# A change to a kernel

A Trainium2 kernel in raw Bass. Each change is traced through the code before it is run; then its result is given, and at the end why.

## The inputs

From the reference program:

~~~python
kernel_name = 'mk_xattn_seq_d2_seqx_r2_9c2c71'
~~~

The reference program's inputs, by name, type and shape:

~~~text
x: float32 [2, 1024, 512]
ctx_1024: float32 [2, 2048, 512]
mask_1x1xSxS_ik0: int32 [1, 1, 1024, 1024]
L0_xattn_Wq: float32 [512, 512]
L0_xattn_bq: float32 [512]
L0_xattn_Wk: float32 [512, 512]
L0_xattn_bk: float32 [512]
L0_xattn_Wv: float32 [512, 512]
L0_xattn_bv: float32 [512]
L0_xattn_Wo: float32 [512, 512]
L0_xattn_bo: float32 [512]
L0_xattn_W1: float32 [512, 2048]
L0_xattn_b1: float32 [2048]
L0_xattn_W2: float32 [2048, 512]
L0_xattn_b2: float32 [512]
L1_xattn_sa_qw: float32 [512, 512]
L1_xattn_sa_qb: float32 [512]
L1_xattn_sa_kw: float32 [512, 512]
L1_xattn_sa_kb: float32 [512]
L1_xattn_sa_vw: float32 [512, 512]
L1_xattn_sa_vb: float32 [512]
L1_xattn_sa_ow: float32 [512, 512]
L1_xattn_sa_ob: float32 [512]
L1_xattn_ca_qw: float32 [512, 512]
L1_xattn_ca_qb: float32 [512]
L1_xattn_ca_kw: float32 [512, 512]
L1_xattn_ca_kb: float32 [512]
L1_xattn_ca_vw: float32 [512, 512]
L1_xattn_ca_vb: float32 [512]
L1_xattn_ca_ow: float32 [512, 512]
L1_xattn_ca_ob: float32 [512]
L1_xattn_w1: float32 [512, 2048]
L1_xattn_b1: float32 [2048]
L1_xattn_w2: float32 [2048, 512]
L1_xattn_b2: float32 [512]
L1_xattn_g1: float32 [512]
L1_xattn_be1: float32 [512]
L1_xattn_g2: float32 [512]
L1_xattn_be2: float32 [512]
L1_xattn_g3: float32 [512]
L1_xattn_be3: float32 [512]
~~~

## The kernel

This version passes the check below. Parts that the changes do not touch are left out, as marked.

~~~python
from contextlib import ExitStack
import concourse.bass as bass
from concourse import mybir
F32 = mybir.dt.float32
F32R = mybir.dt.float32r
BF16 = mybir.dt.bfloat16
I32 = mybir.dt.int32
ALU = mybir.AluOpType
ACT = mybir.ActivationFunctionType
AX = mybir.AxisListType
P = 128
D = 512
KT = D // P
HEADS = 16
HD = D // HEADS
B = 2
SQ = 1024
CH = 512
RT = CH // P
UNITS = B * HEADS
# ... lines 21 to 24 left out
def ds(start, size):
    return bass.ds(start, size)
class Core:
# ... lines 28 to 34 left out
    def sbuf(self, name, shape, dtype=F32):
        return self.stack.enter_context(self.nc.sbuf_tensor(f"{self.tag}_{name}", shape, dtype))
    def psum(self, name, shape, dtype=F32):
        return self.stack.enter_context(self.nc.psum_tensor(f"{self.tag}_{name}", shape, dtype))
    def sem(self, name):
        self.sems.append(self.nc.alloc_semaphore(f"{self.tag}_{name}"))
        return self.sems[-1]
def row_bias(vector, parts=P):
# ... lines 43 to 58 left out
def project(nc, const, tag, src, chunks_per_batch, mats):
    CB = chunks_per_batch
# ... lines 61 to 64 left out
    with ExitStack() as stack:
        core = Core(nc, stack, tag)
# ... lines 67 to 94 left out
        def _(sp):
# ... lines 96 to 106 left out
            def load(c):
                sp.dma_start(x[:, c % 2], src[c * CH:(c + 1) * CH, :].rearrange("(r p) d -> p r d", p=P)).then_inc(
                    x_loaded[c % 2], 16)
# ... lines 110 to 133 left out
        def _(pe):
            with pe.Fori(0, B) as b:
                for j in range(CB):
                    c = b * CB + j
                    pe.wait_ge(x_loaded[j % 2], b * (CB // 2 * 16) + 16 * (j // 2 + 1))
                    for k in range(KT):
                        pe.wait_ge(x_done, c * KT + k + 1)
                        for r in range(RT):
                            turn = nc.tensor.transpose(ps_x[:, k % 2, r * P:(r + 1) * P],
# ... lines 143 to 145 left out
                    for m, mat in enumerate(mats):
                        pe.wait_ge(w_done, m + 1)
                        for g in range(4):
# ... lines 149 to 151 left out
                            for k in range(KT):
# ... lines 153 to 159 left out
                                for i, (stationary, moving) in enumerate(pairs):
                                    mm = nc.tensor.matmul(out, stationary, moving, start=(k == 0 and i == 0),
# ... lines 162 to 164 left out
        def _(act):
            for m in range(M):
                act.wait_ge(w_loaded[m], 32)
                nc.scalar.activation(w_hi[:, m], w_stage[:, m], ACT.Copy).then_inc(w_split, 1)
            with act.Fori(0, B) as b:
                for j in range(CB):
                    c = b * CB + j
                    for k in range(KT):
                        act.wait_ge(x_turned, c * KT + k + 1)
                        nc.scalar.activation(xT_hi[:, k, :], ps_x[:, k % 2, :], ACT.Copy).then_inc(x_hi_done, 1)
                    for i, m in enumerate(T_MATS):
                        for g in range(4):
                            act.wait_ge(y_ready, c * GROUPS + m * 4 + g + 1)
                            act.wait_ge(t_stored[g], c * (len(T_MATS) * 32) + (i + 1) * 32 - 16)
                            nc.scalar.activation(t_hi[:, g, :], ps_y[:, g, :], ACT.Identity,
                                                 bias=b_col[:, m, g:g + 1]).then_inc(t_hi_done, 1)
        @block.vector
        def _(dve):
            dve.sem_inc(x_done, 2)
            dve.sem_inc(y_done, 4)
# ... lines 185 to 187 left out
            with dve.Fori(0, B) as b:
                for j in range(CB):
                    c = b * CB + j
                    for k in range(KT):
                        dve.wait_ge(x_hi_done, c * KT + k + 1)
                        nc.vector.tensor_tensor(xT_lo[:, k, :], ps_x[:, k % 2, :], xT_hi[:, k, :].bitcast(F32),
                                                ALU.subtract).then_inc(x_done, 1)
                    for m, mat in enumerate(mats):
                        for g in range(4):
                            if mat[0] == "T":
                                dve.wait_ge(t_hi_done, c * TG + T_MATS.index(m) * 4 + g + 1)
                                nc.vector.scalar_tensor_tensor(out=t_lo[:, g, :], in0=ps_y[:, g, :], scalar=b_col[:, m, g:g + 1],
                                                               in1=t_hi[:, g, :].bitcast(F32), op0=ALU.add,
                                                               op1=ALU.subtract).then_inc(y_done, 1)
                            else:
                                v = V_MATS.index(m)
                                dve.wait_ge(y_ready, c * GROUPS + m * 4 + g + 1)
                                if g == 0:
                                    dve.wait_ge(v_stored[v], 16 * (c + 1))
# ... lines 207 to 246 stand in the diff
        q_live = core.sem("q_live")
        s_ready = core.sem("s_ready")
        s_done = core.sem("s_done")
        top_chain = core.sem("top_chain")
        parts_done = core.sem("parts_done")
        row_ready = core.sem("row_ready")
# ... lines 253 to 344 stand in the diff
                    if mask:
# ... lines 346 to 429 stand in the diff
                dve.wait_ge(top_chain, at + 2)
                nc.vector.tensor_tensor(rest[:, 0], top[:], parts[:, :, 0], ALU.subtract).then_inc(top_chain, 1)
                dve.wait_ge(top_chain, at + 3)
                nc.vector.tensor_copy(parts[:, :, 1], rest[:, 0]).then_inc(top_chain, 1)
                dve.wait_ge(top_chain, at + 4)
# ... lines 435 to 477 stand in the diff
        self.rows_ready, self.per_chunk, self.credit = rows_ready, per_chunk, credit
        self.g_row = core.sbuf("g_row", [P, D])
        self.s_row = core.sbuf("s_row", [P, D])
        self.stats = core.sbuf("stats", [P, RT, 6])
        self.mv = core.sbuf("mv", [P, RT, 2])
        self.eps = core.sbuf("eps", [P, 1])
        self.pace = core.sbuf("pace", [P, 8])
        self.std = core.sbuf("std", [P, RT])
        self.rstd = core.sbuf("rstd", [P, RT])
        self.loaded = core.sem("norm_loaded")
# ... lines 488 to 494 left out
        self.done = core.sem("norm_done")
    def sync_start(self, sp):
        sp.dma_start(self.g_row[:], row_bias(self.gain)).then_inc(self.loaded, 16)
        sp.dma_start(self.s_row[:], row_bias(self.shift)).then_inc(self.loaded, 16)
# ... lines 499 to 502 left out
    def vector(self, dve, y, c):
# ... lines 504 to 508 left out
        nc.vector.memset(self.pace[:], 0.0)
# ... lines 510 to 512 left out
        nc.vector.reciprocal(self.rstd[:], self.std[:]).then_inc(self.rstd_done, 1)
        dve.wait_ge(self.rstd_done, c + 1)
        for r in range(RT):
            nc.vector.tensor_scalar(y[:, r, :], y[:, r, :], self.mv[:, r, 0:1], self.rstd[:, r:r + 1], ALU.subtract,
                                    ALU.mult).then_inc(self.centred, 1)
    def scalar(self, act, c):
        act.wait_ge(self.var_done, c * RT + RT)
        self.nc.scalar.activation(self.std[:], self.mv[:, :, 1], ACT.Sqrt, bias=self.eps[:, 0:1]).then_inc(self.std_done, 1)
    def pool(self, pool, y, c):
        pool.wait_ge(self.loaded, 32)
        for r in range(RT):
            pool.wait_ge(self.centred, c * RT + r + 1)
# ... lines 525 to 531 stand in the diff
        w_stage = core.sbuf("w_stage", [P, KT, D])
        w_hi = core.sbuf("w_hi", [P, KT, D], F32R)
# ... lines 534 to 539 stand in the diff
        ps_y = core.psum("ps_y", [P, 8, CH])
        w_loaded = core.sem("w_loaded")
        b_loaded = core.sem("b_loaded")
        w_hi_done = core.sem("w_hi_done")
# ... lines 544 to 549 stand in the diff
        y_ready = core.sem("y_ready")
        y_done = core.sem("y_done")
        stored = [core.sem(f"stored{s}") for s in range(2)]
        row_norm = RowNorm(nc, core, *norm, y_done, RT, 8) if norm else None
# ... lines 554 to 567 stand in the diff
                        y_loaded[j], 16)
        @block.tensor
        def _(pe):
            with pe.Fori(0, B) as b:
                for j in range(CB):
                    c = b * CB + j
                    pe.wait_ge(w_done, 1)
                    pe.wait_ge(o_done, c + 1)
                    for r in range(RT):
                        pe.wait_ge(y_done, c * RT + r + 1)
                        rows = slice(r * P, (r + 1) * P)
                        for k in range(KT):
                            for i, (stationary, moving) in enumerate(((o_hi[:, j, k, rows], w_hi[:, k, :]),
                                                                      (o_hi[:, j, k, rows], w_lo[:, k, :]),
                                                                      (o_lo[:, j, k, rows], w_hi[:, k, :]))):
                                mm = nc.tensor.matmul(ps_y[:, j * RT + r, :], stationary, moving, start=(k == 0 and i == 0),
                                                      stop=(k == KT - 1 and i == 2))
                        mm.then_inc(y_ready, 1)
        @block.scalar
        def _(act):
            act.wait_ge(w_loaded, 16)
            nc.scalar.activation(w_hi[:], w_stage[:], ACT.Copy).then_inc(w_hi_done, 1)
            if norm:
# ... lines 591 to 597 stand in the diff
                        row_norm.scalar(act, b * CB + j)
        @block.vector
        def _(dve):
# ... lines 601 to 609 stand in the diff
                for j in range(CB):
                    c = b * CB + j
                    dve.wait_ge(biased, c + 1)
                    for r in range(RT):
                        dve.wait_ge(y_ready, c * RT + r + 1)
                        nc.vector.tensor_tensor(y[:, j, r, :], ps_y[:, j * RT + r, :], y[:, j, r, :], ALU.add).then_inc(y_done, 1)
                    if norm:
                        row_norm.vector(dve, y[:, j], c)
        @block.gpsimd
        def _(pool):
            pool.wait_ge(b_loaded, 16)
            with pool.Fori(0, B) as b:
                for j in range(CB):
                    pool.wait_ge(y_loaded[j], (b + 1) * 16)
                    nc.gpsimd.tensor_tensor(y[:, j], y[:, j], b_row[:].unsqueeze(1).broadcast_to([P, RT, D]), ALU.add).then_inc(
                        biased, 1)
                for j in range(CB):
                    c = b * CB + j
                    if norm:
                        row_norm.pool(pool, y[:, j], c)
                        pool.wait_ge(row_norm.done, (c + 1) * RT)
                    else:
                        pool.wait_ge(y_done, (c + 1) * RT + 8)
                    pool.dma_start(out[ds(pool.snap(c * CH), CH), :].rearrange("(r p) d -> p r d", p=P), y[:, j]).then_inc(stored[j], 16)
            for j in range(CB):
                pool.wait_ge(stored[j], B * 16)
def feed_forward(nc, const, tag, src, w1, b1, w2, b2, function, norm, out):
    CB = SQ // CH
    F = w1.shape[1]
    FT = F // P
    WP = 4
    HR = 3
    with ExitStack() as stack:
        core = Core(nc, stack, tag)
        w_stage = core.sbuf("w_stage", [P, 2, F])
        w1_hi = core.sbuf("w1_hi", [P, KT, F], F32R)
        w1_lo = core.sbuf("w1_lo", [P, KT, F], F32R)
        w2_hi = core.sbuf("w2_hi", [P, FT, D], F32R)
        w2_lo = core.sbuf("w2_lo", [P, FT, D], F32R)
        b1_col = core.sbuf("b1_col", [P, FT])
        b2_row = core.sbuf("b2_row", [P, D])
        y = core.sbuf("y", [P, 2, RT, D])
# ... lines 652 to 674 left out
        stored = [core.sem(f"stored{s}") for s in range(2)]
# ... lines 676 to 689 left out
        def _(sp):
# ... lines 691 to 695 left out
            def load_rows(b, j):
                row = (b * CB + j) * CH
# ... lines 698 to 701 left out
            for n in range(NP):
                if n >= 2:
                    sp.wait_ge(w_done, n - 1)
                at, _, _ = piece(n)
                to = w_stage[:, n % 2, :] if n < WP else w_stage[:, n % 2, :].rearrange("p (k d) -> p k d", d=D)
# ... lines 707 to 712 left out
        def _(pe):
            with pe.Fori(0, B) as b:
                for j in range(CB):
                    c = b * CB + j
                    pe.wait_ge(x_loaded[j], (b + 1) * 16)
                    for k in range(KT):
                        pe.wait_ge(x_done, c * KT + k + 1)
                        for r in range(RT):
                            turn = nc.tensor.transpose(ps_x[:, k % 2, r * P:(r + 1) * P], y[:, j, r, k * P:(k + 1) * P],
# ... lines 722 to 724 left out
                    def hidden(t):
# ... lines 726 to 728 left out
                        for k in range(KT):
                            for i, (stationary, moving) in enumerate(((w1_hi[:, k, cols], xT_hi[:, k, :]),
                                                                      (w1_lo[:, k, cols], xT_hi[:, k, :]),
                                                                      (w1_hi[:, k, cols], xT_lo[:, k, :]))):
                                mm = nc.tensor.matmul(ps_h[:, t % 2, :], stationary, moving, start=(k == 0 and i == 0),
# ... lines 734 to 809 left out
        def _(pool):
# ... lines 811 to 826 left out
def prepare_mask(nc, const, tag, mask, neg_out, negT_out, live_out):
    T = SQ // P
    with ExitStack() as stack:
        core = Core(nc, stack, tag)
        m_in = core.sbuf("m_in", [P, T, SQ], I32)
        off = core.sbuf("off", [P, T, SQ], BF16)
        neg = core.sbuf("neg", [P, T, SQ], BF16)
        negT = core.sbuf("negT", [P, T, SQ], BF16)
        all_off = core.sbuf("all_off", [P, T])
        live = core.sbuf("live", [P, T], BF16)
# ... lines 837 to 840 left out
        loaded = core.sem("loaded")
# ... lines 842 to 849 left out
        stored = core.sem("stored")
        block = stack.enter_context(nc.Block())
        @block.sync
        def _(sp):
# ... lines 854 to 862 left out
        def _(dve):
# ... lines 864 to 871 left out
            nc.vector.tensor_scalar(weight[:], all_off[:], 1.0, -NEG, ALU.add, ALU.mult).then_inc(live_done, 1)
            dve.wait_ge(live_done, 2)
            for t in range(T):
                nc.vector.tensor_scalar(neg[:, t, :], off[:, t, :], weight[:, t:t + 1], None, ALU.mult).then_inc(neg_done, 1)
        @block.tensor
        def _(pe):
            pe.wait_ge(live_done, 1)
            for t in range(T):
                mm = nc.tensor.matmul(ps_l[:, t, :], live[:, t:t + 1].broadcast_to([P, P]), const["identb"][:],
                                      start=True, stop=True)
            mm.then_inc(rows_ready, 1)
            pe.wait_ge(neg_done, T)
            for k in range(T):
                pe.wait_ge(negT_done, k + 1)
                for t in range(T):
                    turn = nc.tensor.transpose(ps_n[:, k % 4, t * P:(t + 1) * P], neg[:, t, k * P:(k + 1) * P],
                                               const["identb"][:])
                turn.then_inc(neg_turned, 1)
        @block.scalar
        def _(act):
            act.sem_inc(negT_done, 4)
            act.wait_ge(rows_ready, 1)
            nc.scalar.activation(live_row[:], ps_l[:], ACT.Copy).then_inc(rows_done, 1)
            for k in range(T):
                act.wait_ge(neg_turned, k + 1)
                nc.scalar.activation(negT[:, k, :], ps_n[:, k % 4, :], ACT.Copy).then_inc(negT_done, 1)
_INS = ["x", "ctx_1024", "mask_1x1xSxS_ik0"] + [f"L0_xattn_{n}" for n in
        ("Wq", "bq", "Wk", "bk", "Wv", "bv", "Wo", "bo", "W1", "b1", "W2", "b2")] + [f"L1_xattn_{n}" for n in
        ("sa_qw", "sa_qb", "sa_kw", "sa_kb", "sa_vw", "sa_vb", "sa_ow", "sa_ob", "ca_qw", "ca_qb", "ca_kw", "ca_kb",
         "ca_vw", "ca_vb", "ca_ow", "ca_ob", "w1", "b1", "w2", "b2", "g1", "be1", "g2", "be2", "g3", "be3")]
def build_program(nc, ins, out):
    x = ins["x"].rearrange("b s d -> (b s) d")
    context = ins["ctx_1024"].rearrange("b s d -> (b s) d")
    mask = ins["mask_1x1xSxS_ik0"].rearrange("a b q k -> (a b q) k")
# ... lines 906 to 908 left out
    SC = ins["ctx_1024"].shape[1]
    def dram(name, shape, dtype=F32):
        return nc.dram_tensor(name, shape, dtype).ap()
    def keys(name, s):
        return dram(f"{name}_hi", (B * D, s)), dram(f"{name}_lo", (B * D, s))
    k0, k2, k1 = keys("k0", SC), keys("k2", SC), keys("k1", SQ)
# ... lines 915 to 921 stand in the diff
    live = dram("live", (P, SQ))
    with ExitStack() as stack:
        const = {
            "ident": stack.enter_context(nc.sbuf_tensor("ident", [P, P], F32)),
            "identb": stack.enter_context(nc.sbuf_tensor("identb", [P, P], BF16)),
            "ones": stack.enter_context(nc.sbuf_tensor("ones", [P, HD], F32)),
        }
        make_identities(nc, const)
# ... lines 930 to 946 stand in the diff
    import concourse.bacc as _bacc
    from concourse import mybir as _mybir
    from concourse.bass_utils import run_bass_kernel_spmd as _run
    nc = _bacc.Bacc("TRN2", target_bir_lowering=False, num_devices=1)
    arrays, aps = {}, {}
    for name in _INS:
        a = _np.ascontiguousarray(inputs[name])
        arrays[f"in_{name}"] = a
        aps[name] = nc.dram_tensor(f"in_{name}", a.shape, _mybir.dt.from_np(a.dtype), kind="ExternalInput").ap()
    shape = tuple(inputs["x"].shape)
    out = nc.dram_tensor("out_rows", shape, F32, kind="ExternalOutput").ap()
# ... lines 958 to 960 left out
~~~

## The check

Each version is built for the chip and then run in the instruction-level simulator with its race detector on. The run must end, and the outputs must be finite and agree with the reference within bounds. A version can fail by a data race, a semaphore race, a deadlock, NaN or inf, wrong values, a read of memory that it has not written, or a refusal by the build. The simulator fills memory that was never written with NaN and refuses most reads of bytes that still belong to an earlier tile. The race detector takes semaphore waits and drains, with what follows from them, as order. Queue order serves between TensorE's matmuls and transposes, except in the row-tile case below; on another engine it does not order a compute instruction's write after an earlier compute instruction's read, whatever the distance. It also counts as data races, when nothing orders them, two engines on one PSUM bank and 32-partition quadrant, reads included; two matmuls from different row tiles of one tiling mode into one bank and quadrant; and two Pool instructions in which different Q7 cores both read or both write the same 16 partitions, the cores being counted from each operand's start partition. A wait on an engine's compute instruction covers its earlier compute instructions. Most reads of SBUF or PSUM bytes last written under another tensor's name are refused, padding included.

## Change 1, to the kernel above

~~~diff
--- before.py
+++ after.py
@@ -207,40 +207,57 @@
                                 nc.vector.tensor_tensor(v_out[:, v, :, g, :], ps_y[:, g, :].rearrange("p (h d) -> p h d", h=HEADS),
                                                         b_row[:, m, :].rearrange("p (h d) -> p h d", h=HEADS),
                                                         ALU.add).then_inc(y_done, 1)
-def attention(nc, const, tag, k_hi, k_lo, q_hi, q_lo, values, outT, mask=None):
+def attention(nc, const, tag, k_hi, k_lo, q_hi, q_lo, values, outT, sums, mask=None):
     S = k_hi.shape[1]
     KB = S // P
     QB = SQ // P
     HALVES = S // 1024
     NS = QB * HALVES
     SLOTS = 4
-    PR = 4
+    PR = 8
+    PAIRS = KB // 2
+    PAIR_SLOTS = 4
+    BLOCKS = KB // 4
     ROWS = 3 * HD + 3
-    AHEAD = ([1, 1, 2] * 4 + [0] * 4) if KB == 16 else [2, 1, 2, 1, 2, 0, 0, 0]
-    TURN = (13, 14) if KB == 16 else (6, 7)
-    assert sum(AHEAD) == NS and len(AHEAD) == KB
+    LEAD = 4
+    AHEAD = [1, 1, 0, 2] * BLOCKS
+    TURN = NS - LEAD + 1
+    assert sum(AHEAD) == NS and NS == KB
     LOADS = 7 * 16
+    LAST = UNITS - 1
+    LOOPS = UNITS // SLOTS - 1
+    uses, step_uses = [], []
+    for k in range(KB):
+        now = [("tile", n) for n in range(sum(AHEAD[:k]), sum(AHEAD[:k + 1]))] + ([("turn", 0)] if k == TURN else [])
+        step_uses.append([(len(uses) + x, use) for x, use in enumerate(now)])
+        uses += now
+    assert len(uses) == NS + 1 and all(kind == "tile" for kind, _ in uses[-2:])
+    PROLOGUE = NS + 1 + LEAD
     with ExitStack() as stack:
         core = Core(nc, stack, tag)
         k_st = core.sbuf("k_st", [P, SLOTS, S], F32R)
         q_st = core.sbuf("q_st", [P, SLOTS, SQ], F32R)
         v_sb = core.sbuf("v_sb", [P, SLOTS, KB, HD])
         prob = core.sbuf("prob", [P, PR, SQ])
-        mx = core.sbuf("mx", [P, NS])
+        pair = core.sbuf("pair", [P, PAIR_SLOTS, SQ])
+        mx = core.sbuf("mx", [P, 2, NS])
         top = core.sbuf("top", [P, QB])
         rest = core.sbuf("rest", [P, 2, QB])
         parts = core.sbuf("parts", [P, QB, 3], BF16)
-        recip = core.sbuf("recip", [P, 2, CH])
+        o_odd = core.sbuf("o_odd", [P, CH])
+        d_odd = core.sbuf("d_odd", [P, CH])
         o_sb = core.sbuf("o_sb", [P, 2, CH])
+        d_sb = core.sbuf("d_sb", [P, 2, CH])
         if mask:
             neg = core.sbuf("neg", [P, QB, S], BF16)
             negT = core.sbuf("negT", [P, KB, SQ], BF16)
             live = core.sbuf("live", [P, SQ])
             junk = core.sbuf("junk", [P, NS, S], BF16)
-            pace = core.sbuf("pace", [P, 8])
+            pace = core.sbuf("pace", [P, NS])
         ps_s = core.psum("ps_s", [P, 2, 2, CH])
         ps_t = core.psum("ps_t", [P, 2, CH])
-        ps_o = core.psum("ps_o", [P, 2, CH])
+        ps_o = core.psum("ps_o", [P, CH])
+        ps_d = core.psum("ps_d", [P, CH])
         loaded = [core.sem(f"loaded{s}") for s in range(SLOTS)]
         mask_loaded = core.sem("mask_loaded")
         minus_ones = core.sem("minus_ones")
@@ -253,92 +270,125 @@
         row_done = core.sem("row_done")
         t_ready = core.sem("t_ready")
         exp_done = core.sem("exp_done")
-        pv_done = core.sem("pv_done")
-        recip_done = core.sem("recip_done")
-        o_done = core.sem("o_done")
+        pair_done = core.sem("pair_done")
+        v_done = core.sem("v_done")
+        d_done = core.sem("d_done")
+        o_half = core.sem("o_half")
+        d_half = core.sem("d_half")
+        o_out = core.sem("o_out")
+        d_out = core.sem("d_out")
         stored = [core.sem(f"stored{s}") for s in range(2)]
         block = stack.enter_context(nc.Block())
+        def stream(i, s, n):
+            return i * (SLOTS * NS) + (s * NS + n)
         @block.sync
         def _(sp):
-            def load(u, slot, row, free=None):
+            def load(u, row, slot):
                 rows = ds(row, HD)
-                if free is not None:
-                    sp.wait_ge(pv_done, free)
                 for part, at in ((k_hi, 0), (k_lo, 1), (k_hi, 2)):
                     sp.dma_start(k_st[at * HD:(at + 1) * HD, slot, :].bitcast(F32), part[rows, :]).then_inc(loaded[slot], 16)
                 for part, at in ((q_hi, 0), (q_hi, 1), (q_lo, 2)):
                     sp.dma_start(q_st[at * HD:(at + 1) * HD, slot, :].bitcast(F32), part[rows, :]).then_inc(loaded[slot], 16)
                 sp.dma_start(v_sb[:, slot].rearrange("p k d -> p (k d)"),
                              values[ds(u, 1)].rearrange("u p f -> (u p) f")).then_inc(loaded[slot], 16)
-            def store(row, slot, ready):
-                sp.wait_ge(o_done, ready)
+            def store(u, row, slot, i, s):
+                sp.wait_ge(o_out, i * SLOTS + (s + 1 + 1))
+                sp.wait_ge(d_out, i * SLOTS + (s + 1 + 1))
                 for half in range(2):
-                    sp.dma_start(outT[ds(row, HD), half * CH:(half + 1) * CH],
-                                 o_sb[half * HD:(half + 1) * HD, slot % 2, :]).then_inc(stored[slot % 2], 16)
+                    queries = slice(half * CH, (half + 1) * CH)
+                    sp.dma_start(outT[ds(row, HD), queries], o_sb[half * HD:(half + 1) * HD, slot % 2, :]).then_inc(
+                        stored[slot % 2], 16)
+                    sp.dma_start(sums[ds(u, 1), queries], d_sb[half * HD:half * HD + 1, slot % 2, :]).then_inc(
+                        stored[slot % 2], 16)
             for slot in range(2):
-                sp.sem_inc(stored[slot], 32)
+                sp.sem_inc(stored[slot], 64)
             for slot in range(SLOTS):
-                load(slot, slot, slot * HD)
+                load(slot, slot * HD, slot)
                 if mask and slot == 0:
                     sp.dma_start(live[:], mask[2]).then_inc(mask_loaded, 16)
                     sp.dma_start(neg[:], mask[0]).then_inc(mask_loaded, 16)
                     sp.dma_start(negT[:], mask[1]).then_inc(mask_loaded, 16)
-            with sp.Fori(0, UNITS // SLOTS - 1) as i:
+            with sp.Fori(0, LOOPS) as i:
                 for slot in range(SLOTS):
-                    u = sp.snap(i * SLOTS + slot + SLOTS)
-                    row = sp.snap((i * SLOTS + slot + SLOTS) * HD)
-                    done = sp.snap((i * SLOTS + slot) * HD)
-                    load(u, slot, row, PR + (i * SLOTS + slot + 1) * KB)
-                    store(done, slot, i * SLOTS + slot + 1 + 2)
-            last = UNITS // SLOTS - 1
+                    u_out, row_out = sp.snap(i * SLOTS + slot), sp.snap((i * SLOTS + slot) * HD)
+                    u_in, row_in = sp.snap(i * SLOTS + slot + SLOTS), sp.snap((i * SLOTS + slot + SLOTS) * HD)
+                    sp.wait_ge(v_done, i * (SLOTS * PAIRS) + ((slot + 1) * PAIRS + PR // 2))
+                    load(u_in, row_in, slot)
+                    store(u_out, row_out, slot, i, slot)
             for slot in range(SLOTS):
-                store((last * SLOTS + slot) * HD, slot, last * SLOTS + slot + 1 + 2)
+                u = LOOPS * SLOTS + slot
+                store(u, u * HD, slot, LOOPS, slot)
             for slot in range(2):
-                sp.wait_ge(stored[slot], 32 + UNITS // 2 * 32)
+                sp.wait_ge(stored[slot], 64 + UNITS // 2 * 64)
         @block.gpsimd
         def _(pool):
-            def wipe(i, slot):
-                pool.wait_ge(loaded[slot], (i + 1) * LOADS)
+            def wipe(i, s):
+                slot = s % SLOTS
+                pool.wait_ge(loaded[slot], (i + s // SLOTS + 1) * LOADS)
                 nc.gpsimd.tensor_tensor(q_st[0:3 * HD, slot, :], q_st[0:3 * HD, slot, :].bitcast(F32), live[0:3 * HD, :],
                                         ALU.mult).then_inc(q_live, 1)
+            def add_pairs(i, s):
+                for p in range(PAIRS):
+                    pool.wait_ge(exp_done, i * (SLOTS * KB) + (s * KB + 2 * p + 2 + 1))
+                    if p % 2 == 0:
+                        pool.wait_ge(d_done, i * (SLOTS * BLOCKS) + (s * BLOCKS + p // 2 + 1))
+                    nc.gpsimd.tensor_tensor(pair[:, p % PAIR_SLOTS, :], prob[:, 2 * p % PR, :], prob[:, (2 * p + 1) % PR, :],
+                                            ALU.add).then_inc(pair_done, 1)
+            def unit(i, s):
+                if mask and not (isinstance(i, int) and i * SLOTS + s + 2 > LAST):
+                    wipe(i, s + 2)
+                add_pairs(i, s)
+            pool.sem_inc(pair_done, PR // 2)
             if mask:
                 pool.wait_ge(mask_loaded, 48)
-                for slot in range(SLOTS):
-                    wipe(0, slot)
-                with pool.Fori(0, UNITS // SLOTS - 1) as i:
-                    for slot in range(SLOTS):
-                        wipe(i + 1, slot)
+                wipe(0, 0)
+                wipe(0, 1)
+            unit(0, 0)
+            with pool.Fori(0, LOOPS) as i:
+                for s in range(1, SLOTS + 1):
+                    unit(i, s)
+            for s in range(1, SLOTS):
+                unit(LOOPS, s)
         @block.tensor
         def _(pe):
-            def first_pass(i, slot, n):
-                qb, half = n // HALVES, n % HALVES
+            def first_pass(at, i, s, n):
+                slot, qb, half = s % SLOTS, n // HALVES, n % HALVES
                 if n == 0:
-                    pe.wait_ge(loaded[slot], (i + 1) * LOADS)
+                    pe.wait_ge(loaded[slot], (i + (s // SLOTS + 1)) * LOADS)
                     if mask:
-                        pe.wait_ge(q_live, i * SLOTS + slot + 1)
-                pe.wait_ge(s_done, i * (SLOTS * NS) + slot * NS + n + 1)
+                        pe.wait_ge(q_live, i * SLOTS + (s + 1))
                 for j in range(2):
-                    mm = nc.tensor.matmul(ps_s[:, n % 2, j, :], q_st[0:3 * HD, slot, qb * P:(qb + 1) * P],
+                    mm = nc.tensor.matmul(ps_s[:, at, j, :], q_st[0:3 * HD, slot, qb * P:(qb + 1) * P],
                                           k_st[0:3 * HD, slot, half * 1024 + j * CH:half * 1024 + (j + 1) * CH],
                                           start=True, stop=True)
                 mm.then_inc(s_ready, 1)
-            def turn_maxima(i, slot, half):
-                if half == 0:
-                    pe.wait_ge(parts_done, i * SLOTS + slot + 1)
-                    pe.wait_ge(o_done, i * SLOTS + slot + 1)
-                else:
-                    pe.wait_ge(row_done, i * (2 * SLOTS) + 2 * slot + 1)
-                for q in range(QB // 2):
-                    mm = nc.tensor.matmul(ps_o[0:3, slot % 2, q * P:(q + 1) * P], parts[:, half * (QB // 2) + q, :],
+            def turn_maxima(at, i, s):
+                pe.wait_ge(parts_done, i * SLOTS + (s + 1))
+                for q in range(QB):
+                    mm = nc.tensor.matmul(ps_s[0:3, at, q // 4, q % 4 * P:(q % 4 + 1) * P], parts[:, q, :],
                                           const["identb"][:], start=True, stop=True)
                 mm.then_inc(row_ready, 1)
-            def second_pass(i, slot, k):
+            def use_tile(i, s, x, use):
+                kind, n = use
+                ahead = 1 if kind == "turn" else 1 + (LEAD + n) // NS
+                if isinstance(i, int) and i * SLOTS + s + ahead > LAST:
+                    return
+                before, period = (uses[x - 2], s) if x >= 2 else (uses[x - 2], s - 1)
+                if before[0] == "turn":
+                    pe.wait_ge(row_done, i * SLOTS + (period + 2))
+                else:
+                    number = stream(i, period + 1, LEAD + before[1] + 1)
+                    pe.wait_ge(s_done, min(number, UNITS * NS) if isinstance(i, int) else number)
+                at = (PROLOGUE + s * (NS + 1) + x) % 2
+                if kind == "turn":
+                    turn_maxima(at, i, s + 1)
+                else:
+                    first_pass(at, i, s + ahead, (LEAD + n) % NS)
+            def second_pass(i, s, k):
+                slot = s % SLOTS
                 if k == 0:
-                    pe.wait_ge(minus_ones, SLOTS)
-                    pe.wait_ge(row_done, i * (2 * SLOTS) + 2 * slot + 2)
-                    if mask:
-                        pe.wait_ge(mask_loaded, 48)
-                pe.wait_ge(exp_done, i * (SLOTS * KB) + slot * KB + k + 1)
+                    pe.wait_ge(row_done, i * SLOTS + (s + 1))
+                pe.wait_ge(exp_done, i * (SLOTS * KB) + (s * KB + k + 1))
                 for j in range(2):
                     mm = nc.tensor.matmul(ps_t[:, j, :], k_st[0:ROWS, slot, k * P:(k + 1) * P],
                                           q_st[0:ROWS, slot, j * CH:(j + 1) * CH], start=True, stop=not mask)
@@ -346,84 +396,120 @@
                         mm = nc.tensor.matmul(ps_t[:, j, :], const["identb"][:], negT[:, k, j * CH:(j + 1) * CH],
                                               start=False, stop=True)
                 mm.then_inc(t_ready, 1)
-            def weigh_values(i, slot, k):
-                pe.wait_ge(exp_done, i * (SLOTS * KB) + slot * KB + k + 1 + 1)
-                if k == 0:
-                    pe.wait_ge(o_done, i * SLOTS + slot + 1)
-                for tile, (left, half) in enumerate(((v_sb[:, slot, k, :], 0), (v_sb[:, slot, k, :], 1),
-                                                     (const["ones"][:], 0), (const["ones"][:], 1))):
-                    mm = nc.tensor.matmul(ps_o[tile * HD:(tile + 1) * HD, slot % 2, :], left,
-                                          prob[:, k % PR, half * CH:(half + 1) * CH], start=(k == 0), stop=(k == KB - 1))
-                mm.then_inc(pv_done, 1)
-            def unit(i, slot, before, after):
-                nxt = None if not after else (i, slot + 1) if slot + 1 < SLOTS else (i + 1, 0)
-                n = 0
+            def four_at_once(out, operands, first, last, done):
+                for tile in range(4):
+                    left, right = operands[tile // 2]
+                    half = tile % 2
+                    mm = nc.tensor.matmul(out[tile * HD:(tile + 1) * HD, :], left, right[:, half * CH:(half + 1) * CH],
+                                          start=first, stop=last)
+                mm.then_inc(done, 1)
+            def weigh_values(i, s, p):
+                slot = s % SLOTS
+                pe.wait_ge(exp_done, i * (SLOTS * KB) + (s * KB + 2 * p + 2 + 1))
+                if p == 0:
+                    pe.wait_ge(o_out, i * SLOTS + (s + 1))
+                four_at_once(ps_o, [(v_sb[:, slot, k, :], prob[:, k % PR, :]) for k in (2 * p, 2 * p + 1)],
+                             p == 0, p == PAIRS - 1, v_done)
+            def sum_up(i, s, m):
+                pe.wait_ge(pair_done, i * (SLOTS * PAIRS) + (s * PAIRS + 2 * m + 2 + PR // 2))
+                if m == 0:
+                    pe.wait_ge(d_out, i * SLOTS + (s + 1))
+                four_at_once(ps_d, [(const["ones"][:], pair[:, p % PAIR_SLOTS, :]) for p in (2 * m, 2 * m + 1)],
+                             m == 0, m == BLOCKS - 1, d_done)
+            def unit(i, s, first=False):
                 for k in range(KB):
-                    for _ in range(AHEAD[k]):
-                        if nxt:
-                            first_pass(*nxt, n)
-                        n += 1
-                    second_pass(i, slot, k)
-                    if k > 0:
-                        weigh_values(i, slot, k - 1)
-                    elif before:
-                        weigh_values(*before, KB - 1)
-                    if nxt and k in TURN:
-                        turn_maxima(*nxt, TURN.index(k))
-            pe.sem_inc(pv_done, PR)
-            for n in range(NS):
-                first_pass(0, 0, n)
-            turn_maxima(0, 0, 0)
-            turn_maxima(0, 0, 1)
-            with pe.Fori(0, UNITS // SLOTS - 1) as i:
-                for slot in range(SLOTS):
-                    unit(i, slot, (i, slot - 1) if slot else None, True)
-                weigh_values(i, SLOTS - 1, KB - 1)
-            last = UNITS // SLOTS - 1
-            for slot in range(SLOTS):
-                unit(last, slot, (last, slot - 1) if slot else None, slot + 1 < SLOTS)
-            weigh_values(last, SLOTS - 1, KB - 1)
+                    for x, use in step_uses[k]:
+                        use_tile(i, s, x, use)
+                    second_pass(i, s, k)
+                    if k % 2 == 0 and k > 0:
+                        weigh_values(i, s, k // 2 - 1)
+                    elif k % 4 == 1 and k > 1:
+                        sum_up(i, s, k // 4 - 1)
+                    elif k == 0 and not first:
+                        weigh_values(i, s - 1, PAIRS - 1)
+                    elif k == 1 and not first:
+                        sum_up(i, s - 1, BLOCKS - 1)
+            pe.sem_inc(v_done, PR // 2)
+            pe.sem_inc(d_done, PAIR_SLOTS // 2)
+            for x in range(PROLOGUE):
+                if x == NS:
+                    turn_maxima(x % 2, 0, 0)
+                else:
+                    n = x - (x > NS)
+                    if x == NS + 2:
+                        pe.wait_ge(row_done, 1)
+                    elif x >= 2:
+                        pe.wait_ge(s_done, n - 1 if x != NS + 1 else NS)
+                    first_pass(x % 2, 0, n // NS, n % NS)
+            pe.wait_ge(minus_ones, SLOTS)
+            if mask:
+                pe.wait_ge(mask_loaded, 48)
+            unit(0, 0, first=True)
+            with pe.Fori(0, LOOPS) as i:
+                for s in range(1, SLOTS + 1):
+                    unit(i, s)
+            for s in range(1, SLOTS):
+                unit(LOOPS, s)
+            weigh_values(LOOPS, SLOTS - 1, PAIRS - 1)
+            sum_up(LOOPS, SLOTS - 1, BLOCKS - 1)
         @block.scalar
         def _(act):
-            def exps(i, slot, k):
-                act.wait_ge(t_ready, i * (SLOTS * KB) + slot * KB + k + 1)
-                act.wait_ge(pv_done, i * (SLOTS * KB) + slot * KB + k + 1)
+            def exps(i, s, k):
+                act.wait_ge(t_ready, i * (SLOTS * KB) + (s * KB + k + 1))
+                if k % 2 == 0:
+                    act.wait_ge(v_done, i * (SLOTS * PAIRS) + (s * PAIRS + k // 2 + 1))
+                    act.wait_ge(pair_done, i * (SLOTS * PAIRS) + (s * PAIRS + k // 2 + 1))
                 nc.scalar.activation(prob[:, k % PR, :], ps_t[:].rearrange("p a b -> p (a b)"), ACT.Exp,
                                      scale=SCALE).then_inc(exp_done, 1)
-            def maxima(i, slot, half):
-                act.wait_ge(row_ready, i * (2 * SLOTS) + 2 * slot + half + 1)
-                nc.scalar.activation(q_st[3 * HD:ROWS, slot, half * CH:(half + 1) * CH], ps_o[0:3, slot % 2, :],
+            def maxima(at, i, s):
+                act.wait_ge(row_ready, i * SLOTS + (s + 1))
+                nc.scalar.activation(q_st[3 * HD:ROWS, s % SLOTS, :], ps_s[0:3, at].rearrange("p a b -> p (a b)"),
                                      ACT.Copy).then_inc(row_done, 1)
-            def unit(i, slot, after):
-                nxt = None if not after else (i, slot + 1) if slot + 1 < SLOTS else (i + 1, 0)
+            def odd_values(i, s):
+                act.wait_ge(v_done, i * (SLOTS * PAIRS) + ((s + 1) * PAIRS + PR // 2))
+                act.wait_ge(o_out, i * SLOTS + (s + 1))
+                nc.scalar.activation(o_odd[0:2 * HD, :], ps_o[2 * HD:4 * HD, :], ACT.Copy).then_inc(o_half, 1)
+            def odd_sums(i, s):
+                act.wait_ge(d_done, i * (SLOTS * BLOCKS) + ((s + 1) * BLOCKS + PAIR_SLOTS // 2))
+                act.wait_ge(d_out, i * SLOTS + (s + 1))
+                nc.scalar.activation(d_odd[0:2 * HD, :], ps_d[2 * HD:4 * HD, :], ACT.Copy).then_inc(d_half, 1)
+            def unit(i, s, first=False):
                 for k in range(KB):
-                    exps(i, slot, k)
-                    if nxt and k in TURN:
-                        maxima(*nxt, TURN.index(k))
+                    exps(i, s, k)
+                    if k == 1 and not first:
+                        odd_values(i, s - 1)
+                    if k == 2 and not first:
+                        odd_sums(i, s - 1)
+                    if k == TURN and not (isinstance(i, int) and i * SLOTS + s + 1 > LAST):
+                        at = (PROLOGUE + s * (NS + 1) + uses.index(("turn", 0))) % 2
+                        maxima(at, i, s + 1)
             act.sem_inc(exp_done, 1)
-            maxima(0, 0, 0)
-            maxima(0, 0, 1)
-            with act.Fori(0, UNITS // SLOTS - 1) as i:
-                for slot in range(SLOTS):
-                    unit(i, slot, True)
-            for slot in range(SLOTS):
-                unit(UNITS // SLOTS - 1, slot, slot + 1 < SLOTS)
+            maxima(NS % 2, 0, 0)
+            unit(0, 0, first=True)
+            with act.Fori(0, LOOPS) as i:
+                for s in range(1, SLOTS + 1):
+                    unit(i, s)
+            for s in range(1, SLOTS):
+                unit(LOOPS, s)
+            odd_values(LOOPS, SLOTS - 1)
+            odd_sums(LOOPS, SLOTS - 1)
         @block.vector
         def _(dve):
             CHAIN = 5
-            def tile_max(i, slot, n):
-                dve.wait_ge(s_ready, i * (SLOTS * NS) + slot * NS + n + 1)
-                tile = ps_s[:, n % 2].rearrange("p a b -> p (a b)")
+            def tile_max(at, i, s, n):
+                dve.wait_ge(s_ready, stream(i, s, n + 1))
+                tile = ps_s[:, at].rearrange("p a b -> p (a b)")
+                to = mx[:, s % 2, n:n + 1]
                 if mask:
                     nc.vector.memset(pace[:, n:n + 1], 0.0)
                     nc.vector.tensor_tensor_reduce(out=junk[:, n, :], in0=tile, in1=neg[:, n, :], scale=1.0, scalar=LOWEST,
-                                                   op0=ALU.add, op1=ALU.max, accum_out=mx[:, n:n + 1]).then_inc(s_done, 1)
+                                                   op0=ALU.add, op1=ALU.max, accum_out=to).then_inc(s_done, 1)
                 else:
-                    nc.vector.reduce_max(mx[:, n:n + 1], tile, AX.X).then_inc(s_done, 1)
-            def split_maxima(i, slot):
-                at = i * (SLOTS * CHAIN) + slot * CHAIN
-                dve.wait_ge(s_done, i * (SLOTS * NS) + (slot + 1) * NS + 2)
-                halves = mx[:].rearrange("p (q h) -> p q h", h=HALVES)
+                    nc.vector.reduce_max(to, tile, AX.X).then_inc(s_done, 1)
+            def split_maxima(i, s):
+                at = i * (SLOTS * CHAIN) + s * CHAIN
+                dve.wait_ge(s_done, stream(i, s, NS))
+                halves = mx[:, s % 2].rearrange("p (q h) -> p q h", h=HALVES)
                 nc.vector.tensor_tensor(top[:], halves[:, :, 0], halves[:, :, HALVES - 1], ALU.max).then_inc(top_chain, 1)
                 dve.wait_ge(top_chain, at + 1)
                 nc.vector.tensor_copy(parts[:, :, 0], top[:]).then_inc(top_chain, 1)
@@ -435,43 +521,50 @@
                 nc.vector.tensor_tensor(rest[:, 1], rest[:, 0], parts[:, :, 1], ALU.subtract).then_inc(top_chain, 1)
                 dve.wait_ge(top_chain, at + 5)
                 nc.vector.tensor_copy(parts[:, :, 2], rest[:, 1]).then_inc(parts_done, 1)
-            def normalise(i, slot):
-                n = i * SLOTS + slot + 1
-                dve.wait_ge(pv_done, PR + n * KB)
-                nc.vector.reciprocal(recip[0:2 * HD, slot % 2, :], ps_o[2 * HD:4 * HD, slot % 2, :]).then_inc(recip_done, 1)
-                dve.wait_ge(recip_done, n)
-                dve.wait_ge(stored[slot % 2], i * (SLOTS // 2 * 32) + slot // 2 * 32 + 32)
-                nc.vector.tensor_tensor(o_sb[0:2 * HD, slot % 2, :], ps_o[0:2 * HD, slot % 2, :], recip[0:2 * HD, slot % 2, :],
-                                        ALU.mult).then_inc(o_done, 1)
-            def unit(i, slot, before, after):
-                nxt = None if not after else (i, slot + 1) if slot + 1 < SLOTS else (i + 1, 0)
-                n = 0
+            def outputs(i, s):
+                slot = s % 2
+                dve.wait_ge(o_half, i * SLOTS + (s + 1))
+                dve.wait_ge(stored[slot], i * (SLOTS // 2 * 64) + (s // 2 * 64 + 64))
+                nc.vector.tensor_tensor(o_sb[0:2 * HD, slot, :], ps_o[0:2 * HD, :], o_odd[0:2 * HD, :], ALU.add).then_inc(o_out, 1)
+            def outputs_sums(i, s):
+                dve.wait_ge(d_half, i * SLOTS + (s + 1))
+                nc.vector.tensor_tensor(d_sb[0:2 * HD, s % 2, :], ps_d[0:2 * HD, :], d_odd[0:2 * HD, :], ALU.add).then_inc(d_out, 1)
+            def use_tile(i, s, x, use):
+                kind, n = use
+                ahead = 1 if kind == "turn" else 1 + (LEAD + n) // NS
+                if kind == "turn" or (isinstance(i, int) and i * SLOTS + s + ahead > LAST):
+                    return
+                tile_max((PROLOGUE + s * (NS + 1) + x) % 2, i, s + ahead, (LEAD + n) % NS)
+                if (LEAD + n) % NS == NS - 1:
+                    split_maxima(i, s + ahead)
+            def unit(i, s, first=False):
                 for k in range(KB):
-                    for _ in range(AHEAD[k]):
-                        if nxt:
-                            tile_max(*nxt, n)
-                        n += 1
-                    if k == 1 and before:
-                        normalise(*before)
-                    if nxt and n == NS and AHEAD[k]:
-                        split_maxima(*nxt)
-            dve.sem_inc(s_done, 2)
-            dve.sem_inc(o_done, 2)
+                    for x, use in step_uses[k]:
+                        use_tile(i, s, x, use)
+                    if k == 1 and not first:
+                        outputs(i, s - 1)
+                    if k == 3 and not first:
+                        outputs_sums(i, s - 1)
+            dve.sem_inc(o_out, 1)
+            dve.sem_inc(d_out, 1)
             for slot in range(SLOTS):
                 nc.vector.memset(k_st[3 * HD:ROWS, slot, :].bitcast(F32), -1.0).then_inc(minus_ones, 1)
             if mask:
                 dve.wait_ge(mask_loaded, 48)
-            for n in range(NS):
-                tile_max(0, 0, n)
-            split_maxima(0, 0)
-            with dve.Fori(0, UNITS // SLOTS - 1) as i:
-                for slot in range(SLOTS):
-                    unit(i, slot, (i, slot - 1) if slot else None, True)
-                normalise(i, SLOTS - 1)
-            last = UNITS // SLOTS - 1
-            for slot in range(SLOTS):
-                unit(last, slot, (last, slot - 1) if slot else None, slot + 1 < SLOTS)
-            normalise(last, SLOTS - 1)
+            for x in range(PROLOGUE):
+                n = x - (x > NS)
+                if x != NS:
+                    tile_max(x % 2, 0, n // NS, n % NS)
+                    if n == NS - 1:
+                        split_maxima(0, 0)
+            unit(0, 0, first=True)
+            with dve.Fori(0, LOOPS) as i:
+                for s in range(1, SLOTS + 1):
+                    unit(i, s)
+            for s in range(1, SLOTS):
+                unit(LOOPS, s)
+            outputs(LOOPS, SLOTS - 1)
+            outputs_sums(LOOPS, SLOTS - 1)
 class RowNorm:
     def __init__(self, nc, core, gain, shift, rows_ready, per_chunk, credit):
         self.nc, self.gain, self.shift = nc, gain, shift
@@ -525,7 +618,7 @@
             self.nc.gpsimd.tensor_tensor(y[:, r, :], y[:, r, :], self.g_row[:], ALU.mult).then_inc(self.gained, 1)
             pool.wait_ge(self.gained, c * RT + r + 1)
             self.nc.gpsimd.tensor_tensor(y[:, r, :], y[:, r, :], self.s_row[:], ALU.add).then_inc(self.done, 1)
-def close_attention(nc, const, tag, oT, w, bias, residual, norm, out):
+def close_attention(nc, const, tag, oT, sums, over_sums, w, bias, residual, norm, out):
     CB = SQ // CH
     with ExitStack() as stack:
         core = Core(nc, stack, tag)
@@ -534,6 +627,8 @@
         w_lo = core.sbuf("w_lo", [P, KT, D], F32R)
         b_row = core.sbuf("b_row", [P, D])
         o_in = core.sbuf("o_in", [P, 2, KT, CH])
+        over = core.sbuf("over", [P, 2, KT, CH])
+        sums_in = core.sbuf("sums_in", [P, 2, UNITS * SQ // P])
         o_hi = core.sbuf("o_hi", [P, 2, KT, CH], F32R)
         o_lo = core.sbuf("o_lo", [P, 2, KT, CH], F32R)
         y = core.sbuf("y", [P, 2, RT, D])
@@ -544,6 +639,11 @@
         w_done = core.sem("w_done")
         o_loaded = [core.sem(f"o_loaded{s}") for s in range(2)]
         y_loaded = [core.sem(f"y_loaded{s}") for s in range(2)]
+        sums_loaded = core.sem("sums_loaded")
+        over_done = core.sem("over_done")
+        over_stored = core.sem("over_stored")
+        over_loaded = [core.sem(f"over_loaded{s}") for s in range(2)]
+        o_divided = core.sem("o_divided")
         o_hi_done = core.sem("o_hi_done")
         o_done = core.sem("o_done")
         biased = core.sem("biased")
@@ -554,14 +654,25 @@
         block = stack.enter_context(nc.Block())
         @block.sync
         def _(sp):
+            flat = [a.rearrange("u (a f) -> (u a) f", a=P // UNITS) for a in (sums, over_sums)]
+            sp.dma_start(sums_in[:, 0, :], flat[0]).then_inc(sums_loaded, 16)
             sp.dma_start(w_stage[:], w.rearrange("(k p) n -> p k n", p=P)).then_inc(w_loaded, 16)
             sp.dma_start(b_row[:], row_bias(bias)).then_inc(b_loaded, 16)
             if norm:
                 row_norm.sync_start(sp)
+            sp.wait_ge(over_done, 1)
+            sp.dma_start(flat[1], sums_in[:, 1, :]).then_inc(over_stored, 16)
+            sp.wait_ge(over_stored, 16)
             for b in range(B):
                 for j in range(CB):
                     if b > 0:
                         sp.wait_ge(stored[j], b * 16)
+                    for k in range(KT):
+                        for h in range(P // HD):
+                            unit = b * HEADS + k * (P // HD) + h
+                            sp.dma_start(over[h * HD:(h + 1) * HD, j, k, :],
+                                         over_sums[unit:unit + 1, j * CH:(j + 1) * CH].broadcast_to([HD, CH])).then_inc(
+                                             over_loaded[j], 16)
                     sp.dma_start(o_in[:, j], oT[b * D:(b + 1) * D, j * CH:(j + 1) * CH].rearrange("(k p) q -> p k q", p=P)).then_inc(
                         o_loaded[j], 16)
                     sp.dma_start(y[:, j], residual[(b * CB + j) * CH:(b * CB + j + 1) * CH, :].rearrange("(r p) d -> p r d", p=P)).then_inc(
@@ -591,7 +702,7 @@
                 row_norm.scalar_start(act)
             with act.Fori(0, B) as b:
                 for j in range(CB):
-                    act.wait_ge(o_loaded[j], (b + 1) * 16)
+                    act.wait_ge(o_divided, b * CB + j + 1)
                     nc.scalar.activation(o_hi[:, j], o_in[:, j], ACT.Copy).then_inc(o_hi_done, 1)
                 for j in range(CB):
                     if norm:
@@ -601,9 +712,15 @@
             dve.sem_inc(y_done, 8)
             if norm:
                 row_norm.vector_start(dve)
+            dve.wait_ge(sums_loaded, 16)
+            nc.vector.reciprocal(sums_in[:, 1, :], sums_in[:, 0, :]).then_inc(over_done, 1)
             dve.wait_ge(w_hi_done, 1)
             nc.vector.tensor_tensor(w_lo[:], w_stage[:], w_hi[:].bitcast(F32), ALU.subtract).then_inc(w_done, 1)
             with dve.Fori(0, B) as b:
+                for j in range(CB):
+                    dve.wait_ge(o_loaded[j], (b + 1) * 16)
+                    dve.wait_ge(over_loaded[j], (b + 1) * (16 * HEADS))
+                    nc.vector.tensor_tensor(o_in[:, j], o_in[:, j], over[:, j], ALU.mult).then_inc(o_divided, 1)
                 for j in range(CB):
                     dve.wait_ge(o_hi_done, b * CB + j + 1)
                     nc.vector.tensor_tensor(o_lo[:, j], o_in[:, j], o_hi[:, j].bitcast(F32), ALU.subtract).then_inc(o_done, 1)
@@ -915,7 +1032,8 @@
     q0, q1, q2 = keys("q0", SQ), keys("q1", SQ), keys("q2", SQ)
     v0, v2 = (dram(n, (UNITS, P, SC // P * HD)) for n in ("v0", "v2"))
     v1 = dram("v1", (UNITS, P, SQ // P * HD))
-    o0, o1, o2 = (dram(n, (B * D, SQ)) for n in ("o0", "o1", "o2"))
+    o0, o1, o2 = ((dram(n, (B * D, SQ)), dram(f"{n}_sums", (UNITS, SQ))) for n in ("o0", "o1", "o2"))
+    over = [dram(f"over_sums{n}", (UNITS, SQ)) for n in range(3)]
     rows = [dram(f"rows{n}", (B * SQ, D)) for n in range(4)]
     T = SQ // P
     neg, negT = dram("neg", (P, T, SQ), BF16), dram("negT", (P, T, SQ), BF16)
@@ -930,17 +1048,17 @@
         project(nc, const, "ctx0", context, SC // CH, [("T", p["Wk"], p["bk"], *k0), ("V", p["Wv"], p["bv"], v0)])
         project(nc, const, "ctx2", context, SC // CH, [("T", t["ca_kw"], t["ca_kb"], *k2), ("V", t["ca_vw"], t["ca_vb"], v2)])
         project(nc, const, "query0", x, SQ // CH, [("T", p["Wq"], p["bq"], *q0)])
-        attention(nc, const, "attn0", *k0, *q0, v0, o0)
-        close_attention(nc, const, "close0", o0, p["Wo"], p["bo"], x, None, rows[0])
+        attention(nc, const, "attn0", *k0, *q0, v0, *o0)
+        close_attention(nc, const, "close0", *o0, over[0], p["Wo"], p["bo"], x, None, rows[0])
         feed_forward(nc, const, "ff0", rows[0], p["W1"], p["b1"], p["W2"], p["b2"], ACT.Gelu_apprx_tanh, None, rows[1])
         prepare_mask(nc, const, "mask", mask, neg, negT, live)
         project(nc, const, "self", rows[1], SQ // CH, [("T", t["sa_qw"], t["sa_qb"], *q1), ("T", t["sa_kw"], t["sa_kb"], *k1),
                                                        ("V", t["sa_vw"], t["sa_vb"], v1)])
-        attention(nc, const, "attn1", *k1, *q1, v1, o1, (neg, negT, live))
-        close_attention(nc, const, "close1", o1, t["sa_ow"], t["sa_ob"], rows[1], (t["g1"], t["be1"]), rows[2])
+        attention(nc, const, "attn1", *k1, *q1, v1, *o1, (neg, negT, live))
+        close_attention(nc, const, "close1", *o1, over[1], t["sa_ow"], t["sa_ob"], rows[1], (t["g1"], t["be1"]), rows[2])
         project(nc, const, "query2", rows[2], SQ // CH, [("T", t["ca_qw"], t["ca_qb"], *q2)])
-        attention(nc, const, "attn2", *k2, *q2, v2, o2)
-        close_attention(nc, const, "close2", o2, t["ca_ow"], t["ca_ob"], rows[2], (t["g2"], t["be2"]), rows[3])
+        attention(nc, const, "attn2", *k2, *q2, v2, *o2)
+        close_attention(nc, const, "close2", *o2, over[2], t["ca_ow"], t["ca_ob"], rows[2], (t["g2"], t["be2"]), rows[3])
         feed_forward(nc, const, "ff1", rows[3], t["w1"], t["b1"], t["w2"], t["b2"], ACT.Relu, (t["g3"], t["be3"]), out_rows)
 def kernel(**inputs):
     import numpy as _np
~~~

### Trace

1. The diff, hunk by hunk.
   - `attention` constants: `PR` 4→8, new `PAIRS`, `PAIR_SLOTS`, `BLOCKS`, `LEAD`, `AHEAD`, `TURN`, `uses`, `PROLOGUE`.
   - Buffers: `pair`, `mx` with two slots, `o_odd`, `d_odd`, `d_sb` added, `recip` removed. PSUM: `ps_o` one bank, `ps_d` one bank.
   - Semaphores: `pv_done`, `recip_done`, `o_done` give way to `pair_done`, `v_done`, `d_done`, `o_half`, `d_half`, `o_out`, `d_out`.
   - Sync: stores add `sums`. Pool: wipes and pair adds. PE, ACT and DVE loops are rewritten with a unit peeled in front.
   - `close_attention`: `over`, `sums_in`, reciprocal, DRAM round trip, multiply. `build_program`: new DRAM tensors.

2. Constants. `S` is `SC` (the name `ctx_1024` suggests 1024, which is read at run time) or 1024 for self. With S=1024: KB=8, HALVES=1, NS=8, PAIRS=4, BLOCKS=2, AHEAD=[1,1,0,2,1,1,0,2], sum 8, TURN=5. With S=2048 KB=16, NS=16 also satisfies the assert. uses: k0 tile0 (x0), k1 tile1 (x1), k3 tiles 2,3 (x2,x3), k4 tile4 (x4), k5 tile5 (x5) and turn (x6), k7 tiles 6,7 (x7,x8). Nine uses, the last two tiles; the assert holds. PROLOGUE=13. PSUM: `ps_s` 4 banks, `ps_t` 2, `ps_o` 1, `ps_d` 1, which is 8 of 8.

3. Is the score-tile ring right? The slot is `(13 + 9s + x) % 2`. SLOTS periods are 36 uses, even, so dropping `i` is sound. Each use must wait for use x-2.
   - Prologue: x0..7 are unit 0 tiles, x=8 turn, x9..12 are unit 1 tiles 0..3. For x=2, n=2, the wait is `s_done` 1: tile 0. For x=9, n=8, the wait is NS=8: x7 read. For x=10, `row_done` 1. For x=11, n=10, `s_done` 9 covers stream tile 8 (x9). For x=12, n=11, `s_done` 10. Good.
   - The turn at x=8 has no wait on x6, but waits `parts_done` 1, which DVE issues after `s_done` 8.
   - Main, unit 0: x=0: `uses[-2]`=tile 6, period -1: stream(0,0,4+6+1)=11, which is tile index 10, x=11; its slot is 1, and 13%2 is 1. Good. x=1: tile 7, count 12. x=2: tile 0, period 0: stream(0,1,5)=13, tile 12, made at x0 of unit 0. x=8: before is x6, the turn: `row_done` period+2 = 2, the maxima for unit 1. x=7: before x5, tile 5: stream(0,1,10)=18; tile 5 of period 0 is number 8+4+5+1=18. x=6, turn: before x4, tile 4, count 17. All agree.

4. Is the turn timely? Unit 1 tile 7 is (LEAD+n)=7, n=3, at k3. Then DVE runs `split_maxima(i, s+1)`, and PE turns at k=5. `mx[:, s%2]`: split of unit 1 at k3, next tiles (unit 2) go to the other `mx` slot. `split_maxima` reads after waiting `s_done` at `stream(i,s,NS)`; tiles of unit u+2 in the same slot come long after on DVE, and DVE's top_chain waits cover the read. `parts` is rewritten one unit later: DVE waits `s_ready` of tiles following the turn on PE, and TensorE matmuls complete in order, so the turn has read `parts`. The last tile before the next split is a PE instruction issued after the turn. Closed.

5. The turn writes `ps_s[0:3, at, q//4, ...]`, eight 128-column blocks over two banks, each `start=True`. A later start clears bits only, and none accumulates. ACT reads [0:3, 1024] into `q_st[96:99]`, F32R, 1024 wide: shape matches. Is that write ordered after the old reader of slot rows 96..98 four units before? ACT waits `row_ready`, after all second passes of the older unit on PE. First passes read rows 0:96 only. `row_done` is awaited by `second_pass` at `i*SLOTS+s+1`. Good.

6. Loads. Slot u+4 is loaded after `v_done >= (slot+1)*4+4`, at i=0 slot 0: 8. `v_done` seed 4, so 8 means unit 0's four `weigh_values` calls are done. PE's second passes precede them in order. ACT's write of `q_st[96:99]` is a different row range and precedes. Pool's `wipe` of the slot precedes by `q_live`. First pass of u+4 waits `loaded[slot] >= (i + s//4 + 1)*112`: for s=5, slot 1, i=0: 224. In the prologue and loop s+ahead reaches 6: slot 2, 224. Good.
   Can this deadlock? First pass of unit 4 tile 0 is in unit 2 (ahead 2, x4, k4). Its load waits only on unit 0's values, done in unit 1. SP order: load(4), store(0), load(5)... `store(0)` waits `o_out` 2, from DVE at unit 1 k1. Fine.

7. Store count. `o_out >= i*4+s+2`, seed 1: unit 0 needs 2. `stored` seed 64, 4 DMAs × 16 = 64 per unit. `outputs(i,s)` waits 64*(unit//2)+64: unit 0 needs 64, unit 2 needs 128. In the loop s runs 1..4; s=5 never passes as s-1≤3 for outputs... `outputs(i, s-1)` with s=1..4 gives 0..3, slot s%2, exact. Does `d_sb` have its own guard? `outputs_sums` has no wait on `stored`, but runs on DVE after `outputs` of the same unit waited for all 64, which include the sums stores. Closed. Two units' stores share `stored[slot]`, but the next pair's cannot start before the wait is met. The load semaphore likewise is awaited at full counts before reload.

8. ACT/PE/Pool rings. `exps(k)` even k waits `v_done >= s*4+k/2+1` with seed 4: pair index g=s*4+k/2 needs g-4 completed, i.e. g+1-4 = g-3 pairs: pair g-4 done. Same for `pair_done`. `prob` slot 2p%8 is right; odd k is covered by the even wait. PE `second_pass` waits `exp_done >= s*8+k+1`, seed 1: all earlier exps done, freeing `ps_t`. `weigh_values(p)` waits 2p+3: exps 2p and 2p+1 done. At k=2 p=0: ready after exp 1, before second_pass(3). No cycle: exp 1 needs t_ready of k=1 only.
   Pool `add_pairs`: `d_done` for p even: s*2+p/2+1, seed 2; block g needs g-2 done (g+1-2=g-1 blocks, index g-2). `pair` slots p%4, p..p+1. For odd p the previous wait covers. `sum_up(m)`: pair_done 2m+2+4. PE k=5: m=0; k=1 next: m=1. Pool is ahead enough: exps wait 4 pairs back.

9. Four-tile matmuls: row tile. `v_sb` and `ones` have K=128, N columns, `tile*HD` column offset 0..96. Different column tiles in one bank, each in its own quadrant; `start` clears only written quadrants. Row tiles agree. Value accumulators: quadrants 0,1 sum even keys (halves 0,1), 2,3 odd. `ps_o` first written after `o_out >= s+1`, i.e. prior unit's sum complete; and ACT's `o_odd` read precedes by `o_half`. `o_out` for unit s-1 comes from DVE k=1, while PE needs it at k=2 of unit s. `weigh_values(s-1, last)` is at k=0. ACT `odd_values` at k=1 after exp 1. DVE's k=1 `outputs` waits `o_half`; PE meanwhile needs `s_done` from tiles before and after: at k=3 x2 waits use x0, DVE tile at k0. No cycle. `odd_sums`: ACT at k=2 waits `d_done` of `sum_up` at PE k=1, after second_pass(1); it needs only Pool. DVE k=3 `outputs_sums` then waits `d_half`. PE `sum_up` m=0 at k=5 waits `d_out`. DVE at k3 does tiles 2,3 then split, then outputs_sums. Fine.

10. Bank collision of `ps_o`: ACT reads quadrants 2-3 and DVE reads 0-1, ordered by `o_half`. For `ps_d` the same. DVE's operands: PSUM [0:64] and `o_odd[0:64]`, one PSUM input. `o_odd` rewrite waits `o_out`. ACT shifts partitions 64→0, as the former reciprocal did between quadrants; a write at start 0 is normal.

11. Pool `wipe(i, s+2)`: initial wipes 0,1; unit 0 wipes 2. `LOOPS`=7: the loop reaches unit 28, wiping 30; tail s=1 wipes 31, s=2: 28+2+2=32>31, skipped. `pool.wait_ge(loaded[slot], (i+s//4+1)*112)` for s=6: slot 2, 224 at i=0. Does the Pool stall the chain? Unit 4's wipe occurs before add_pairs of unit 2, waiting for load(4), which follows unit 0's values. Load(6) is waited before add_pairs(4); it follows store(1), which needs `d_out` of unit 1. Fine. First pass of unit 4 tile 0 (within unit 2) waits `q_live` 5. Good.12. `close_attention`. `flat` is 32×1024 → 128×256, matching `sums_in[:, 0, :]`. SP loads sums before its `over_done` wait, so DVE can meet it. Sixteen broadcast DMAs × 16 = 256 = `16 * HEADS`. `over_sums` is read only after `over_stored` 16. Unit `b*16+k*4+h` matches oT rows. Reloading `over[j]` at b=1 waits `stored[j]`, which follows the multiply through `o_divided`, the matmuls and y. ACT now waits `o_divided`, so the in-place multiply precedes its copy; DVE's `o_lo` read follows `o_hi_done`.

13. The tail guards. Unit 30 (LOOPS=7, s=2): the turn at x6 follows a skipped x4; number 32*7+24+9=257, clipped to 256. All 256 tiles have then been read, so it is reachable. Unit 31 skips every use on PE, DVE and ACT alike.

14. DVE reuse across splits: `rest[:, 1]` and `mx` are rewritten after `split_maxima` has waited on a later `s_done`, which covers the earlier DVE instructions. `junk[:, n]` of the next unit follows the wait for `stream(i,s,NS)`. SBUF, masked attention: about 16+16+4+32+16+12+52 KiB plus small buffers, near 150 of 208.

15. Forecast. No fault was found. The riskiest new access is the turn's write into the shared `ps_s` ring with its two-back wait; it closes with `before, period = ...` and `row_done`, whose numbers agree in step 3. Next is the DRAM round trip of the sums, closed by `sp.wait_ge(over_stored, 16)`. The version should pass.

Verdict before the run: it passes the check (chance of passing: 86 in 100).

### Result

The version passed the check.

## Why change 1 passed

A near version deadlocked:

~~~text
DeadlockException: Deadlock detected!
simulate(): machine quiescent with 7 timeline(s) still parked — deadlock:
  The program has branches, so an instruction said to be still to come may never run.
  Core 0: PE is stuck at I-4953 (EventSemaphore, just before kernel.py:368): attn0_s_done (Sem110) is 512 and must be >= 513. Everything found on this core that adds to it has run; DVE I-6352 (TensorReduce, kernel.py:507) is the last in program order.
  Core 0: PL is stuck at I-3489 (EventSemaphore, just before kernel.py:335): attn0_exp_done (Sem116) is 494 and must be >= 495. ACT I-5711 (Activation, kernel.py:461) would add 1, but ACT is stuck at it; 18 more instructions would add to it.
[cut]
~~~

From that version to this one:

~~~diff
--- before.py
+++ after.py
@@ -378,5 +378,6 @@
                     pe.wait_ge(row_done, i * SLOTS + (period + 2))
                 else:
-                    pe.wait_ge(s_done, stream(i, period + 1, LEAD + before[1] + 1))
+                    number = stream(i, period + 1, LEAD + before[1] + 1)
+                    pe.wait_ge(s_done, min(number, UNITS * NS) if isinstance(i, int) else number)
                 at = (PROLOGUE + s * (NS + 1) + x) % 2
                 if kind == "turn":
~~~

The riskiest place is the end of the unit stream. `use_tile` makes each use of a `ps_s` slot wait for the use two before, and near the end that earlier use may have been skipped by `i * SLOTS + s + ahead > LAST`.

The message pins the size: `attn0_s_done` stops at 512 = 32 × 16, so `attn0` has `NS` 16. There `TURN` is 13 and the turn is use 14, two after tile 12. In unit 30 (`LOOPS` 7, `s` 2) the turn for unit 31 still runs, but tile 12 would belong to unit 32 and is skipped. The unclipped wait is 7·64 + 48 + 17 = 513, which no increment reaches, so PE parks before the second pass of key block 13.

The Pool line fits: 494 is the seed 1 plus 480 + 13 exps, while `add_pairs` at pair 6 needs 480 + 12 + 3 = 495.

`min(number, UNITS * NS) if isinstance(i, int) else number` lowers the wait to 512: every score tile is read, so the slot is free. Inside the `Fori` no use is skipped, so the plain number stands. The rule comes from the code: a wait must not exceed the increments that will run.

On a chip. No chip run of this version is shown, and a pass in the simulator leaves that open.

The trace in hindsight. The forecast was right. Step 13 decided it: it found the turn of unit 30 behind a skipped tile and the clip that frees it.

Step 2's "the name `ctx_1024` suggests 1024" was a guess, and wrong for `attn0`: the message's 512 = 32 × 16 gives `NS` 16 and S 2048. Step 2 did note that S=2048 also satisfies the assert, but steps 3, 4, 6, 8, 9 and 13 counted with the self-attention sizes only; in `attn0`, for example, the split of step 4 comes at k11 and the turn at k13. Step 13's "257, clipped to 256" is 224 + 24 + 9 there; in `attn0` it is 448 + 48 + 17 = 513, clipped to 512, by the same mechanism. Recounted, the other numbers hold for `NS` 8.

The pass settles the untraced 16-block loops for this checker.

To carry over. When a software-pipelined loop skips uses in its last units, recompute each wait that refers to an earlier use and check that its count never exceeds the increments that really run, at every shape the function is called with.
